# GNN residual LayerNorm: block-wise start-up of the x and weight splits, a Newton step on the reciprocal deviation, and a reordered last adjacency group

A Trainium2 kernel in raw Bass, reviewed for correctness before it was run.

## The reference

~~~python
import numpy as np
import jax
import jax.numpy as jnp
def _softmax(x, axis=-1):
    return jax.nn.softmax(x, axis=axis)
def _gelu(x):
    return jax.nn.gelu(x, approximate=True)
def _silu(x):
    return jax.nn.silu(x)
def _sigmoid(x):
    return jax.nn.sigmoid(x)
def _layernorm(x, axis=-1, eps=1e-05):
    m = jnp.mean(x, axis=axis, keepdims=True)
    v = jnp.var(x, axis=axis, keepdims=True)
    return (x - m) / jnp.sqrt(v + eps)
def _scatter_add(tgt, idx, src, axis=0):
    return tgt.at[idx].add(src)
def _segment_sum(src, seg, n):
    return jax.ops.segment_sum(src, seg, n)
kernel_name = 'mk_adj_resnorm_d1_adj_r2_8c7bab'
def setup_inputs(seed: int=0):
    np.random.seed(seed)
    _w = jnp.asarray
    def _rec_inputs():
        import jax
        import jax.numpy as jnp
        _gk = jax.random.key(seed)
        x = 7.22e-05 + 1 * jax.random.normal(jax.random.fold_in(_gk, 1), (4096, 512), jnp.float32)
        _a = jax.random.bernoulli(jax.random.fold_in(_gk, 2), 0.00195312, (4096, 4096))
        _a = jnp.logical_or(_a, jnp.swapaxes(_a, -1, -2))
        _a = jnp.logical_or(_a, jnp.eye(4096, dtype=bool))
        _af = _a.astype(jnp.float32)
        _af = _af * jax.random.uniform(jax.random.fold_in(_gk, 3), (4096, 4096), jnp.float32, 0.05, 1)
        adj = _af
        return (x, adj)
    x, adj = _rec_inputs()
    def _L0_gnn_setup():
        import jax, jax.numpy as jnp
        import numpy as np
        N = 4096
        IN_FEATURES = 512
        OUT_FEATURES = 512
        key = jax.random.key(seed)
        k_x, k_adj, k_w, k_b = jax.random.split(key, 4)
        x = jax.random.normal(k_x, (N, IN_FEATURES), dtype=jnp.float32)
        adj = jax.random.uniform(k_adj, (N, N), dtype=jnp.float32)
        stdv = 1.0 / np.sqrt(OUT_FEATURES)
        weight = jax.random.uniform(k_w, (IN_FEATURES, OUT_FEATURES), dtype=jnp.float32, minval=-stdv, maxval=stdv)
        bias = jax.random.uniform(k_b, (OUT_FEATURES,), dtype=jnp.float32, minval=-stdv, maxval=stdv)
        return {'x': x, 'adj': adj, 'weight': weight, 'bias': bias}
    _L0_gnn_all = _L0_gnn_setup()
    _L0_gnn_in = {k: v for k, v in _L0_gnn_all.items() if k in ('weight', 'bias')}
    del _L0_gnn_all
    return {'x': x, 'adj': adj, 'L0_gnn_weight': _L0_gnn_in['weight'], 'L0_gnn_bias': _L0_gnn_in['bias']}
def reference(x, adj, L0_gnn_weight, L0_gnn_bias):
    import jax
    import jax.numpy as jnp
    def _L0_gnn_ref(x, adj, weight, bias):
        import jax, jax.numpy as jnp
        import numpy as np
        N = 4096
        IN_FEATURES = 512
        OUT_FEATURES = 512
        support = jnp.matmul(x, weight)
        output = jnp.matmul(adj, support)
        return output + bias
    x = _layernorm(x + _L0_gnn_ref(x, adj, L0_gnn_weight, L0_gnn_bias), axis=-1)
    return x
_drawn_inputs = setup_inputs
def setup_inputs(seed=0):
    import zlib
    import numpy as np
    out = dict(_drawn_inputs(seed))
    spreads = {}
    factors = {'L0_gnn_bias': 3.97}
    for name, (base, spread) in spreads.items():
        noise = np.random.default_rng([zlib.crc32(name.encode()), seed]).standard_normal(out[name].shape)
        drawn = base * np.exp(spread * noise) if base else spread * noise
        out[name] = jnp.asarray(drawn.astype(out[name].dtype))
    for name, factor in factors.items():
        out[name] = (out[name] * factor).astype(out[name].dtype)
    return out
~~~

## The kernel before

This version passed the check below.

~~~python
import concourse.bass as bass
from concourse import mybir
from contextlib import ExitStack
P = 128
def gnn_residual_layernorm(nc: bass.Bass, x: bass.AP, xT: bass.AP, adjT: bass.AP, weight: bass.AP,
                           bias: bass.AP, out: bass.AP):
    fp32 = mybir.dt.float32
    fp32r = mybir.dt.float32r
    ALU = mybir.AluOpType
    ACT = mybir.ActivationFunctionType
    N, F = x.shape
    ROWS = adjT.shape[3]
    TILES = ROWS // P
    KB = adjT.shape[2]
    GROUPS = N // ROWS
    X_CHUNKS = F // P // KB
    A_CHUNKS = N // P // KB
    RAW = 4
    PARTS = 2
    XN = GROUPS * X_CHUNKS
    EPS = 1e-5
    DMA = 16
    assert X_CHUNKS == PARTS and A_CHUNKS % RAW == 0 and XN % RAW == 0 and F <= 512
    ctx = ExitStack()
    with ctx:
        def sb(name, shape, dt=fp32):
            return ctx.enter_context(nc.sbuf_tensor(name, shape, dt))
        def sem(name):
            return ctx.enter_context(nc.semaphore(name))
        raw = sb("raw", [P, RAW, KB, ROWS])
        hi = sb("hi", [P, PARTS, KB, ROWS], fp32r)
        lo = sb("lo", [P, PARTS, KB, ROWS], fp32r)
        w_hi = sb("w_hi", [P, F // P, F], fp32r)
        w_lo = sb("w_lo", [P, F // P, F], fp32r)
        s_hi = sb("s_hi", [P, N // P, F], fp32r)
        s_lo = sb("s_lo", [P, N // P, F], fp32r)
        bias_all = sb("bias_all", [P, F])
        rows = sb("rows", [P, 2, TILES, F])
        w_raw = rows[:, 0]
        stats = sb("stats", [P, TILES, 6])
        mean_var = sb("mean_var", [P, TILES, 2])
        std = sb("std", [P, TILES, 1])
        rstd = sb("rstd", [P, TILES, 1])
        eps = sb("eps", [P, 1])
        acc = ctx.enter_context(nc.psum_tensor("acc", [P, 2, TILES, F], fp32))
        w_landed = [sem(f"w_landed{c}") for c in range(X_CHUNKS)]
        raw_landed = [sem(f"raw_landed{r}") for r in range(RAW)]
        bias_landed = sem("bias_landed")
        x_landed = sem("x_landed")
        w_hi_ready = sem("w_hi_ready")
        w_lo_ready = sem("w_lo_ready")
        hi_ready = sem("hi_ready")
        lo_ready = sem("lo_ready")
        tiles_multiplied = sem("tiles_multiplied")
        s_hi_ready = sem("s_hi_ready")
        banks_drained = sem("banks_drained")
        residual_ready = sem("residual_ready")
        eps_ready = sem("eps_ready")
        var_ready = sem("var_ready")
        std_ready = sem("std_ready")
        rstd_ready = sem("rstd_ready")
        normalized = sem("normalized")
        stored = sem("stored")
        last_stored = sem("last_stored")
        x_rows = x.rearrange("(g p t) f -> g p t f", p=P, t=TILES)
        out_rows = out.rearrange("(g p t) f -> g p t f", p=P, t=TILES)
        w_rows = weight.rearrange("(b p) f -> p b f", p=P)
        def x_complete(g, t):
            return g * (X_CHUNKS * TILES) + ((X_CHUNKS - 1) * TILES + t + 1)
        def a_complete(g, t):
            return g * (A_CHUNKS * TILES) + ((XN + A_CHUNKS - 1) * TILES + t + 1)
        block = ctx.enter_context(nc.Block())
        @block.sync
        def _(sp):
            for c in range(X_CHUNKS):
                sp.dma_start(w_raw[:, c * KB:(c + 1) * KB], w_rows[:, c * KB:(c + 1) * KB]).then_inc(w_landed[c], DMA)
                sp.dma_start(raw[:, c], xT[c]).then_inc(raw_landed[c], DMA)
            for r in range(X_CHUNKS, RAW):
                sp.dma_start(raw[:, r], xT[r]).then_inc(raw_landed[r], DMA)
            with sp.Fori(1, XN // RAW) as q:
                for r in range(RAW):
                    sp.wait_ge(lo_ready, q * RAW + (r + 1 - RAW))
                    sp.dma_start(raw[:, r], xT[q * RAW + r]).then_inc(raw_landed[r], DMA)
            with sp.Fori(0, GROUPS * A_CHUNKS // RAW) as q:
                for r in range(RAW):
                    sp.wait_ge(lo_ready, q * RAW + (XN + r + 1 - RAW))
                    sp.dma_start(raw[:, r], adjT[q * RAW + r]).then_inc(raw_landed[r], DMA)
            g = GROUPS - 1
            for t in range(TILES):
                sp.wait_ge(normalized, g * TILES + t + 1)
                sp.dma_start(out_rows[g, :, t], rows[:, g % 2, t]).then_inc(last_stored, DMA)
            sp.wait_ge(last_stored, TILES * DMA)
        @block.gpsimd
        def _(pool):
            nc.gpsimd.memset(eps[:], EPS).then_inc(eps_ready, 1)
            pool.dma_start(bias_all[:], bias.unsqueeze(0).to_broadcast([P, F])).then_inc(bias_landed, DMA)
            pool.wait_ge(bias_landed, DMA)
            pool.wait_ge(w_lo_ready, X_CHUNKS)
            def prepare(g, slot):
                pool.dma_start(rows[:, slot], x_rows[g]).then_inc(x_landed, DMA)
                pool.wait_ge(x_landed, (g + 1) * DMA)
                for t in range(TILES):
                    last = nc.gpsimd.tensor_tensor(rows[:, slot, t], rows[:, slot, t], bias_all[:], ALU.add)
                last.then_inc(residual_ready, 1)
            def store(g, slot):
                pool.wait_ge(normalized, (g + 1) * TILES)
                pool.dma_start(out_rows[g], rows[:, slot]).then_inc(stored, DMA)
                pool.wait_ge(stored, (g + 1) * DMA)
            prepare(0, 0)
            prepare(1, 1)
            with pool.Fori(0, GROUPS // 2 - 1) as i:
                for h in range(2):
                    store(i * 2 + h, h)
                    prepare(i * 2 + (2 + h), h)
            store(GROUPS - 2, 0)
        @block.scalar
        def _(act):
            def split(base, slot, waits=True):
                act.wait_ge(raw_landed[slot], base * (DMA // RAW) + DMA)
                if waits:
                    act.wait_ge(tiles_multiplied, base * TILES + (slot + 1 - PARTS) * TILES)
                nc.scalar.activation(hi[:, slot % PARTS], raw[:, slot], ACT.Copy).then_inc(hi_ready, 1)
            def drain(g, half):
                for t in range(TILES):
                    act.wait_ge(tiles_multiplied, x_complete(g, t))
                    nc.scalar.activation(s_hi[:, g * TILES + t], acc[:, half, t], ACT.Copy).then_inc(s_hi_ready, 1)
            def tile_std(g, t):
                act.wait_ge(var_ready, g * TILES + (t + 1))
                nc.scalar.activation(std[:, t], mean_var[:, t, 1:2], ACT.Sqrt, bias=eps[:]).then_inc(std_ready, 1)
            for c in range(X_CHUNKS):
                act.wait_ge(w_landed[c], DMA)
                nc.scalar.activation(w_hi[:, c * KB:(c + 1) * KB], w_raw[:, c * KB:(c + 1) * KB],
                                     ACT.Copy).then_inc(w_hi_ready, 1)
                split(0, c, waits=False)
            for slot in range(X_CHUNKS, RAW):
                split(0, slot)
            drain(0, 0)
            with act.Fori(1, GROUPS // 2) as q:
                split(q * RAW, 0)
                split(q * RAW, 1)
                drain(q * 2 - 1, 1)
                split(q * RAW, 2)
                split(q * RAW, 3)
                drain(q * 2, 0)
            split(XN, 0)
            split(XN, 1)
            drain(GROUPS - 1, 1)
            split(XN, 2)
            split(XN, 3)
            with act.Fori(XN + RAW, XN + A_CHUNKS, RAW) as n:
                for slot in range(RAW):
                    split(n, slot)
            act.wait_ge(eps_ready, 1)
            with act.Fori(1, GROUPS) as g:
                first = g * A_CHUNKS + XN
                for slot in range(RAW):
                    split(first, slot)
                    if slot >= 1:
                        tile_std(g - 1, slot - 1)
                split(first + RAW, 0)
                tile_std(g - 1, TILES - 1)
                for slot in range(1, RAW):
                    split(first + RAW, slot)
                with act.Fori(2 * RAW, A_CHUNKS, RAW) as c:
                    for slot in range(RAW):
                        split(first + c, slot)
            for t in range(TILES):
                tile_std(GROUPS - 1, t)
        @block.vector
        def _(dve):
            def split(base, slot):
                dve.wait_ge(hi_ready, base + (slot + 1))
                nc.vector.tensor_tensor(lo[:, slot % PARTS], raw[:, slot], hi[:, slot % PARTS].bitcast(fp32),
                                        ALU.subtract).then_inc(lo_ready, 1)
            def drain(g, half):
                for t in range(TILES):
                    dve.wait_ge(s_hi_ready, g * TILES + (t + 1))
                    nc.vector.tensor_tensor(s_lo[:, g * TILES + t], acc[:, half, t],
                                            s_hi[:, g * TILES + t].bitcast(fp32),
                                            ALU.subtract).then_inc(banks_drained, 1)
            def norm(g, half, t):
                k = g * TILES + (t + 1)
                y = rows[:, half, t]
                if t == 0:
                    dve.wait_ge(residual_ready, g + 1)
                dve.wait_ge(tiles_multiplied, a_complete(g, t))
                nc.vector.tensor_tensor(y, acc[:, half, t], y, ALU.add).then_inc(banks_drained, 1)
                dve.wait_ge(banks_drained, k + GROUPS * TILES)
                nc.vector.bn_stats(stats[:, t], y)
                dve.drain()
                nc.vector.bn_aggr(mean_var[:, t], stats[:, t]).then_inc(var_ready, 1)
                dve.wait_ge(std_ready, k)
                nc.vector.reciprocal(rstd[:, t], std[:, t]).then_inc(rstd_ready, 1)
                dve.wait_ge(rstd_ready, k)
                nc.vector.tensor_scalar(y, y, mean_var[:, t, 0:1], rstd[:, t], ALU.subtract,
                                        ALU.mult).then_inc(normalized, 1)
            for c in range(X_CHUNKS):
                dve.wait_ge(w_hi_ready, c + 1)
                nc.vector.tensor_tensor(w_lo[:, c * KB:(c + 1) * KB], w_raw[:, c * KB:(c + 1) * KB],
                                        w_hi[:, c * KB:(c + 1) * KB].bitcast(fp32),
                                        ALU.subtract).then_inc(w_lo_ready, 1)
                split(0, c)
            for slot in range(X_CHUNKS, RAW):
                split(0, slot)
            drain(0, 0)
            with dve.Fori(1, GROUPS // 2) as q:
                split(q * RAW, 0)
                split(q * RAW, 1)
                drain(q * 2 - 1, 1)
                split(q * RAW, 2)
                split(q * RAW, 3)
                drain(q * 2, 0)
            split(XN, 0)
            split(XN, 1)
            drain(GROUPS - 1, 1)
            split(XN, 2)
            split(XN, 3)
            with dve.Fori(XN + RAW, XN + A_CHUNKS, RAW) as n:
                for slot in range(RAW):
                    split(n, slot)
            def group(g, done_half):
                first = g * A_CHUNKS + XN
                for slot in range(RAW):
                    split(first, slot)
                    if slot >= 1:
                        norm(g - 1, done_half, slot - 1)
                split(first + RAW, 0)
                norm(g - 1, done_half, TILES - 1)
                for slot in range(1, RAW):
                    split(first + RAW, slot)
                with dve.Fori(2 * RAW, A_CHUNKS, RAW) as c:
                    for slot in range(RAW):
                        split(first + c, slot)
            with dve.Fori(0, GROUPS // 2 - 1) as i:
                group(i * 2 + 1, 0)
                group(i * 2 + 2, 1)
            group(GROUPS - 1, 0)
            for t in range(TILES):
                norm(GROUPS - 1, 1, t)
        @block.tensor
        def _(pe):
            def chunk(n, slot, half, moving_hi, moving_lo, first, last):
                pe.wait_ge(lo_ready, n + 1)
                for t in range(TILES):
                    cut = slice(t * P, (t + 1) * P)
                    for b in range(KB):
                        start, stop = first and b == 0, last and b == KB - 1
                        nc.tensor.matmul(acc[:, half, t], hi[:, slot, b, cut], moving_hi(b), start=start, stop=False)
                        nc.tensor.matmul(acc[:, half, t], hi[:, slot, b, cut], moving_lo(b), start=False, stop=False)
                        mm = nc.tensor.matmul(acc[:, half, t], lo[:, slot, b, cut], moving_hi(b), start=False,
                                              stop=stop)
                    mm.then_inc(tiles_multiplied, 1)
            def x_group(g, half):
                for c in range(X_CHUNKS):
                    if isinstance(g, int) and g == 0:
                        pe.wait_ge(w_lo_ready, c + 1)
                    chunk(g * X_CHUNKS + c, c % PARTS, half, lambda b: w_hi[:, c * KB + b], lambda b: w_lo[:, c * KB + b],
                          c == 0, c == X_CHUNKS - 1)
            x_group(0, 0)
            x_group(1, 1)
            with pe.Fori(1, GROUPS // 2) as i:
                for half in range(2):
                    pe.wait_ge(banks_drained, i * (2 * TILES) + (half - 1) * TILES)
                    x_group(i * 2 + half, half)
            def a_group(g, half):
                n = g * A_CHUNKS + XN
                def a_chunk(c, slot, first, last):
                    pe.wait_ge(banks_drained, c * KB + KB)
                    chunk(n + c, slot, half, lambda b: s_hi[:, c * KB + b], lambda b: s_lo[:, c * KB + b], first, last)
                pe.wait_ge(banks_drained, (g + (GROUPS - 1)) * TILES)
                for slot in range(PARTS):
                    a_chunk(slot, slot, slot == 0, False)
                with pe.Fori(1, A_CHUNKS // PARTS - 1) as k:
                    for slot in range(PARTS):
                        a_chunk(k * PARTS + slot, slot, False, False)
                for slot in range(PARTS):
                    a_chunk(A_CHUNKS - PARTS + slot, slot, False, slot == PARTS - 1)
            with pe.Fori(0, GROUPS // 2) as i:
                for half in range(2):
                    a_group(i * 2 + half, half)
_OUTS = [((4096, 512), 'float32')]
def _chunks(a, kb=2, permute=False):
    import numpy as _np
    n, k = a.shape
    rows = 512
    if permute:
        v = a.reshape(n // rows, 128, rows // 128, k // (128 * kb), kb, 128).transpose(0, 3, 5, 4, 2, 1)
    else:
        v = a.reshape(n // rows, rows // 128, 128, k // (128 * kb), kb, 128).transpose(0, 3, 5, 4, 1, 2)
    return _np.ascontiguousarray(v).reshape(-1, 128, kb, rows)
def kernel(x, adj, L0_gnn_weight, L0_gnn_bias):
    import numpy as _np
    import concourse.bacc as _bacc
    from concourse import mybir as _mybir
    from concourse.bass_utils import run_bass_kernel_spmd as _run
    nc = _bacc.Bacc("TRN2", target_bir_lowering=False, num_devices=1)
    x, adj = _np.asarray(x), _np.asarray(adj)
    ins = {
        "x": _np.ascontiguousarray(x),
        "xT": _chunks(x),
        "adjT": _chunks(adj, permute=True),
        "weight": _np.ascontiguousarray(L0_gnn_weight),
        "bias": _np.ascontiguousarray(L0_gnn_bias),
    }
    arrays, args = {}, []
    for name, a in ins.items():
        arrays[f"in_{name}_dram"] = a
        args.append(nc.dram_tensor(f"in_{name}_dram", a.shape, _mybir.dt.from_np(a.dtype), kind="ExternalInput").ap())
    for i, (shape, dtype) in enumerate(_OUTS):
        dt = _mybir.dt.from_np(_np.dtype(dtype))
        args.append(nc.dram_tensor(f"out_{i}_dram", shape, dt, kind="ExternalOutput").ap())
    gnn_residual_layernorm(nc, *args)
    r = _run(nc, [arrays], core_ids=[0])
    return r.results[0]["out_0_dram"]
~~~

## The change

The change shortens both ends of the kernel. At the start, the first two x chunks and the weight arrive, are split into high and low parts, and are multiplied per 128-row block, with the weight split moved wholly to the vector engine. At the end, the last row group finishes its final two chunks tile by tile, so that normalization and stores of early tiles overlap the remaining matmuls. The inverse deviation gains one Newton step from `var_eps`, which also removes the `eps` tile and its semaphore.

~~~diff
--- before.py
+++ after.py
@@ -18,8 +18,9 @@
     RAW = 4
     PARTS = 2
     XN = GROUPS * X_CHUNKS
     EPS = 1e-5
+    RSTD_STEPS = 4
     DMA = 16
     assert X_CHUNKS == PARTS and A_CHUNKS % RAW == 0 and XN % RAW == 0 and F <= 512
     ctx = ExitStack()
     with ctx:
@@ -38,28 +39,32 @@
         rows = sb("rows", [P, 2, TILES, F])
         w_raw = rows[:, 0]
         stats = sb("stats", [P, TILES, 6])
         mean_var = sb("mean_var", [P, TILES, 2])
+        var_eps = sb("var_eps", [P, TILES, 1])
         std = sb("std", [P, TILES, 1])
         rstd = sb("rstd", [P, TILES, 1])
-        eps = sb("eps", [P, 1])
+        newton = sb("newton", [P, TILES, 1])
         acc = ctx.enter_context(nc.psum_tensor("acc", [P, 2, TILES, F], fp32))
-        w_landed = [sem(f"w_landed{c}") for c in range(X_CHUNKS)]
+        w_landed = [sem(f"w_landed{b}") for b in range(F // P)]
+        block_landed = [sem(f"block_landed{c}") for c in range(X_CHUNKS)]
         raw_landed = [sem(f"raw_landed{r}") for r in range(RAW)]
         bias_landed = sem("bias_landed")
         x_landed = sem("x_landed")
         w_hi_ready = sem("w_hi_ready")
         w_lo_ready = sem("w_lo_ready")
+        block_hi_ready = sem("block_hi_ready")
+        block_lo_ready = sem("block_lo_ready")
         hi_ready = sem("hi_ready")
         lo_ready = sem("lo_ready")
         tiles_multiplied = sem("tiles_multiplied")
         s_hi_ready = sem("s_hi_ready")
         banks_drained = sem("banks_drained")
         residual_ready = sem("residual_ready")
-        eps_ready = sem("eps_ready")
-        var_ready = sem("var_ready")
+        mean_var_ready = sem("mean_var_ready")
+        var_eps_ready = sem("var_eps_ready")
         std_ready = sem("std_ready")
-        rstd_ready = sem("rstd_ready")
+        rstd_steps = sem("rstd_steps")
         normalized = sem("normalized")
         stored = sem("stored")
         last_stored = sem("last_stored")
         x_rows = x.rearrange("(g p t) f -> g p t f", p=P, t=TILES)
@@ -67,15 +72,20 @@
         w_rows = weight.rearrange("(b p) f -> p b f", p=P)
         def x_complete(g, t):
             return g * (X_CHUNKS * TILES) + ((X_CHUNKS - 1) * TILES + t + 1)
         def a_complete(g, t):
+            if isinstance(g, int) and g == GROUPS - 1:
+                return (g * A_CHUNKS + XN + A_CHUNKS - PARTS) * TILES + PARTS * (t + 1)
             return g * (A_CHUNKS * TILES) + ((XN + A_CHUNKS - 1) * TILES + t + 1)
         block = ctx.enter_context(nc.Block())
         @block.sync
         def _(sp):
             for c in range(X_CHUNKS):
-                sp.dma_start(w_raw[:, c * KB:(c + 1) * KB], w_rows[:, c * KB:(c + 1) * KB]).then_inc(w_landed[c], DMA)
-                sp.dma_start(raw[:, c], xT[c]).then_inc(raw_landed[c], DMA)
+                for b in range(KB):
+                    w_block = c * KB + b
+                    landed = raw_landed[c] if b == KB - 1 else block_landed[c]
+                    sp.dma_start(raw[:, c, b], xT[c, :, b]).then_inc(landed, DMA)
+                    sp.dma_start(w_raw[:, w_block], w_rows[:, w_block]).then_inc(w_landed[w_block], DMA)
             for r in range(X_CHUNKS, RAW):
                 sp.dma_start(raw[:, r], xT[r]).then_inc(raw_landed[r], DMA)
             with sp.Fori(1, XN // RAW) as q:
                 for r in range(RAW):
@@ -91,12 +101,11 @@
                 sp.dma_start(out_rows[g, :, t], rows[:, g % 2, t]).then_inc(last_stored, DMA)
             sp.wait_ge(last_stored, TILES * DMA)
         @block.gpsimd
         def _(pool):
-            nc.gpsimd.memset(eps[:], EPS).then_inc(eps_ready, 1)
             pool.dma_start(bias_all[:], bias.unsqueeze(0).to_broadcast([P, F])).then_inc(bias_landed, DMA)
             pool.wait_ge(bias_landed, DMA)
-            pool.wait_ge(w_lo_ready, X_CHUNKS)
+            pool.wait_ge(w_lo_ready, F // P)
             def prepare(g, slot):
                 pool.dma_start(rows[:, slot], x_rows[g]).then_inc(x_landed, DMA)
                 pool.wait_ge(x_landed, (g + 1) * DMA)
                 for t in range(TILES):
@@ -114,25 +123,24 @@
                     prepare(i * 2 + (2 + h), h)
             store(GROUPS - 2, 0)
         @block.scalar
         def _(act):
-            def split(base, slot, waits=True):
+            def split(base, slot):
                 act.wait_ge(raw_landed[slot], base * (DMA // RAW) + DMA)
-                if waits:
-                    act.wait_ge(tiles_multiplied, base * TILES + (slot + 1 - PARTS) * TILES)
+                act.wait_ge(tiles_multiplied, base * TILES + (slot + 1 - PARTS) * TILES)
                 nc.scalar.activation(hi[:, slot % PARTS], raw[:, slot], ACT.Copy).then_inc(hi_ready, 1)
             def drain(g, half):
                 for t in range(TILES):
                     act.wait_ge(tiles_multiplied, x_complete(g, t))
                     nc.scalar.activation(s_hi[:, g * TILES + t], acc[:, half, t], ACT.Copy).then_inc(s_hi_ready, 1)
             def tile_std(g, t):
-                act.wait_ge(var_ready, g * TILES + (t + 1))
-                nc.scalar.activation(std[:, t], mean_var[:, t, 1:2], ACT.Sqrt, bias=eps[:]).then_inc(std_ready, 1)
-            for c in range(X_CHUNKS):
-                act.wait_ge(w_landed[c], DMA)
-                nc.scalar.activation(w_hi[:, c * KB:(c + 1) * KB], w_raw[:, c * KB:(c + 1) * KB],
-                                     ACT.Copy).then_inc(w_hi_ready, 1)
-                split(0, c, waits=False)
+                act.wait_ge(var_eps_ready, g * TILES + (t + 1))
+                nc.scalar.activation(std[:, t], var_eps[:, t], ACT.Sqrt).then_inc(std_ready, 1)
+            for c in range(X_CHUNKS):
+                for b in range(KB):
+                    landed, ready = (raw_landed, hi_ready) if b == KB - 1 else (block_landed, block_hi_ready)
+                    act.wait_ge(landed[c], DMA)
+                    nc.scalar.activation(hi[:, c, b], raw[:, c, b], ACT.Copy).then_inc(ready, 1)
             for slot in range(X_CHUNKS, RAW):
                 split(0, slot)
             drain(0, 0)
             with act.Fori(1, GROUPS // 2) as q:
@@ -149,9 +157,8 @@
             split(XN, 3)
             with act.Fori(XN + RAW, XN + A_CHUNKS, RAW) as n:
                 for slot in range(RAW):
                     split(n, slot)
-            act.wait_ge(eps_ready, 1)
             with act.Fori(1, GROUPS) as g:
                 first = g * A_CHUNKS + XN
                 for slot in range(RAW):
                     split(first, slot)
@@ -187,20 +194,38 @@
                 nc.vector.tensor_tensor(y, acc[:, half, t], y, ALU.add).then_inc(banks_drained, 1)
                 dve.wait_ge(banks_drained, k + GROUPS * TILES)
                 nc.vector.bn_stats(stats[:, t], y)
                 dve.drain()
-                nc.vector.bn_aggr(mean_var[:, t], stats[:, t]).then_inc(var_ready, 1)
+                nc.vector.bn_aggr(mean_var[:, t], stats[:, t]).then_inc(mean_var_ready, 1)
+                dve.wait_ge(mean_var_ready, k)
+                nc.vector.tensor_scalar(var_eps[:, t], mean_var[:, t, 1:2], EPS, None,
+                                        ALU.add).then_inc(var_eps_ready, 1)
+                done = g * (TILES * RSTD_STEPS) + t * RSTD_STEPS
                 dve.wait_ge(std_ready, k)
-                nc.vector.reciprocal(rstd[:, t], std[:, t]).then_inc(rstd_ready, 1)
-                dve.wait_ge(rstd_ready, k)
+                nc.vector.reciprocal(rstd[:, t], std[:, t]).then_inc(rstd_steps, 1)
+                dve.wait_ge(rstd_steps, done + 1)
+                nc.vector.tensor_scalar(newton[:, t], rstd[:, t], rstd[:, t], var_eps[:, t], ALU.mult,
+                                        ALU.mult).then_inc(rstd_steps, 1)
+                dve.wait_ge(rstd_steps, done + 2)
+                nc.vector.tensor_scalar(newton[:, t], newton[:, t], -0.5, 1.5, ALU.mult,
+                                        ALU.add).then_inc(rstd_steps, 1)
+                dve.wait_ge(rstd_steps, done + 3)
+                nc.vector.tensor_scalar(rstd[:, t], newton[:, t], rstd[:, t], None, ALU.mult).then_inc(rstd_steps, 1)
+                dve.wait_ge(rstd_steps, done + 4)
                 nc.vector.tensor_scalar(y, y, mean_var[:, t, 0:1], rstd[:, t], ALU.subtract,
                                         ALU.mult).then_inc(normalized, 1)
             for c in range(X_CHUNKS):
-                dve.wait_ge(w_hi_ready, c + 1)
-                nc.vector.tensor_tensor(w_lo[:, c * KB:(c + 1) * KB], w_raw[:, c * KB:(c + 1) * KB],
-                                        w_hi[:, c * KB:(c + 1) * KB].bitcast(fp32),
-                                        ALU.subtract).then_inc(w_lo_ready, 1)
-                split(0, c)
+                for b in range(KB):
+                    w_block = c * KB + b
+                    hi_done, lo_done = (hi_ready, lo_ready) if b == KB - 1 else (block_hi_ready, block_lo_ready)
+                    dve.wait_ge(hi_done, c + 1)
+                    nc.vector.tensor_tensor(lo[:, c, b], raw[:, c, b], hi[:, c, b].bitcast(fp32),
+                                            ALU.subtract).then_inc(lo_done, 1)
+                    dve.wait_ge(w_landed[w_block], DMA)
+                    nc.vector.tensor_copy(w_hi[:, w_block], w_raw[:, w_block]).then_inc(w_hi_ready, 1)
+                    dve.wait_ge(w_hi_ready, w_block + 1)
+                    nc.vector.tensor_tensor(w_lo[:, w_block], w_raw[:, w_block], w_hi[:, w_block].bitcast(fp32),
+                                            ALU.subtract).then_inc(w_lo_ready, 1)
             for slot in range(X_CHUNKS, RAW):
                 split(0, slot)
             drain(0, 0)
             with dve.Fori(1, GROUPS // 2) as q:
@@ -238,47 +263,71 @@
             for t in range(TILES):
                 norm(GROUPS - 1, 1, t)
         @block.tensor
         def _(pe):
-            def chunk(n, slot, half, moving_hi, moving_lo, first, last):
+            def products(t, b, slot, half, moving_hi, moving_lo, start, stop):
+                cut = slice(t * P, (t + 1) * P)
+                out_tile = acc[:, half, t]
+                nc.tensor.matmul(out_tile, hi[:, slot, b, cut], moving_hi, start=start, stop=False)
+                nc.tensor.matmul(out_tile, hi[:, slot, b, cut], moving_lo, start=False, stop=False)
+                return nc.tensor.matmul(out_tile, lo[:, slot, b, cut], moving_hi, start=False, stop=stop)
+            def x_chunk(n, c, half):
                 pe.wait_ge(lo_ready, n + 1)
                 for t in range(TILES):
-                    cut = slice(t * P, (t + 1) * P)
                     for b in range(KB):
-                        start, stop = first and b == 0, last and b == KB - 1
-                        nc.tensor.matmul(acc[:, half, t], hi[:, slot, b, cut], moving_hi(b), start=start, stop=False)
-                        nc.tensor.matmul(acc[:, half, t], hi[:, slot, b, cut], moving_lo(b), start=False, stop=False)
-                        mm = nc.tensor.matmul(acc[:, half, t], lo[:, slot, b, cut], moving_hi(b), start=False,
-                                              stop=stop)
-                    mm.then_inc(tiles_multiplied, 1)
-            def x_group(g, half):
-                for c in range(X_CHUNKS):
-                    if isinstance(g, int) and g == 0:
-                        pe.wait_ge(w_lo_ready, c + 1)
-                    chunk(g * X_CHUNKS + c, c % PARTS, half, lambda b: w_hi[:, c * KB + b], lambda b: w_lo[:, c * KB + b],
-                          c == 0, c == X_CHUNKS - 1)
-            x_group(0, 0)
-            x_group(1, 1)
+                        k = c * KB + b
+                        last = products(t, b, c, half, w_hi[:, k], w_lo[:, k], k == 0, k == F // P - 1)
+                    last.then_inc(tiles_multiplied, 1)
+            for c in range(X_CHUNKS):
+                for b in range(KB):
+                    k = c * KB + b
+                    pe.wait_ge(lo_ready if b == KB - 1 else block_lo_ready, c + 1)
+                    pe.wait_ge(w_lo_ready, k + 1)
+                    for t in range(TILES):
+                        last = products(t, b, c, 0, w_hi[:, k], w_lo[:, k], k == 0, k == F // P - 1)
+                        if b == KB - 1:
+                            last.then_inc(tiles_multiplied, 1)
+            for c in range(X_CHUNKS):
+                x_chunk(X_CHUNKS + c, c, 1)
             with pe.Fori(1, GROUPS // 2) as i:
                 for half in range(2):
                     pe.wait_ge(banks_drained, i * (2 * TILES) + (half - 1) * TILES)
-                    x_group(i * 2 + half, half)
-            def a_group(g, half):
+                    for c in range(X_CHUNKS):
+                        x_chunk(i * (2 * X_CHUNKS) + (half * X_CHUNKS + c), c, half)
+            def a_chunk(n, c, slot, half, first=False, last=False):
+                pe.wait_ge(lo_ready, n + 1)
+                pe.wait_ge(banks_drained, c * KB + KB)
+                for t in range(TILES):
+                    for b in range(KB):
+                        k = c * KB + b
+                        mm = products(t, b, slot, half, s_hi[:, k], s_lo[:, k], first and b == 0,
+                                      last and b == KB - 1)
+                    mm.then_inc(tiles_multiplied, 1)
+            def a_group(g, half, last_group=False):
                 n = g * A_CHUNKS + XN
-                def a_chunk(c, slot, first, last):
-                    pe.wait_ge(banks_drained, c * KB + KB)
-                    chunk(n + c, slot, half, lambda b: s_hi[:, c * KB + b], lambda b: s_lo[:, c * KB + b], first, last)
                 pe.wait_ge(banks_drained, (g + (GROUPS - 1)) * TILES)
                 for slot in range(PARTS):
-                    a_chunk(slot, slot, slot == 0, False)
-                with pe.Fori(1, A_CHUNKS // PARTS - 1) as k:
+                    a_chunk(n + slot, slot, slot, half, first=slot == 0)
+                with pe.Fori(1, A_CHUNKS // PARTS - 1) as i:
                     for slot in range(PARTS):
-                        a_chunk(k * PARTS + slot, slot, False, False)
-                for slot in range(PARTS):
-                    a_chunk(A_CHUNKS - PARTS + slot, slot, False, slot == PARTS - 1)
-            with pe.Fori(0, GROUPS // 2) as i:
+                        a_chunk(n + i * PARTS + slot, i * PARTS + slot, slot, half)
+                c = A_CHUNKS - PARTS
+                if not last_group:
+                    for slot in range(PARTS):
+                        a_chunk(n + (c + slot), c + slot, slot, half, last=slot == PARTS - 1)
+                    return
+                pe.wait_ge(lo_ready, n + A_CHUNKS)
+                for t in range(TILES):
+                    for slot in range(PARTS):
+                        for b in range(KB):
+                            k = (c + slot) * KB + b
+                            mm = products(t, b, slot, half, s_hi[:, k], s_lo[:, k], False, k == N // P - 1)
+                        mm.then_inc(tiles_multiplied, 1)
+            with pe.Fori(0, GROUPS // 2 - 1) as i:
                 for half in range(2):
                     a_group(i * 2 + half, half)
+            a_group(GROUPS - 2, 0)
+            a_group(GROUPS - 1, 1, last_group=True)
 _OUTS = [((4096, 512), 'float32')]
 def _chunks(a, kb=2, permute=False):
     import numpy as _np
     n, k = a.shape
~~~

## The check

The check is the build for the chip, then a run in the instruction-level simulator with its race detector on. The run must end, and the outputs must be finite and agree with the reference within bounds. The ways it can end:

A. it passes
B. a data race: two accesses to the same memory (SBUF, PSUM or DRAM) that nothing orders, a PSUM bank conflict among them
C. a semaphore race: a wait that different increments can meet, or an increment or clear that is not ordered with a wait and can change what the wait sees
D. deadlock or hang: instructions wait on each other for ever, whether the build finds the cycle, the simulator stops, or the run times out
E. NaN or inf turns up in an output or on the way
F. wrong values: finite, but they differ from the reference by more than the check allows
G. a read of memory that was never written or still holds another tile's data, or an access out of bounds
H. the build refuses the kernel: no space, an operand or instruction that the hardware rules do not allow, or a check of the builder such as low-precision accumulation
I. the chip stops the program with an error

## The review, before the run

With the given shapes, TILES=4, KB=2, GROUPS=8, X_CHUNKS=2, A_CHUNKS=16 and XN=16.

**Start-up loads.** Block 0 of chunk c raises `block_landed[c]` and block 1 raises `raw_landed[c]`. Each semaphore therefore has one 16-count transfer in flight, and ACT waits `landed[c]` at 16 for the matching block. After the first fill `raw_landed[c]` is 16, as before, so the later wait `base * (DMA // RAW) + DMA` still fits. Each weight block has its own `w_landed[w_block]`.

**Start-up splits.** Only block 1 raises `hi_ready` and `lo_ready`, so both stand at 2 after the first two chunks, as before. DVE waits `block_hi_ready` or `hi_ready` at c+1 before it reads `hi[:, c, b]`.

PE waits the matching low semaphore and `w_lo_ready` at k+1. `w_lo` follows `w_hi` behind `dve.wait_ge(w_hi_ready, w_block + 1)`, so that wait covers both weight parts.

**Reuse of `raw`, `hi`, `lo`, `w_raw`.** SP refills `raw[:, 0]` at `lo_ready` 1. DVE's block-0 read is earlier in the same in-order queue, and both ACT reads precede it through the hi semaphores. The passing version already relied on in-order completion, with one increment behind four Pool adds.

`split(0, 2)` waits `tiles_multiplied` at 4, which arrives only after all matmuls of chunk 0, both blocks. Pool overwrites `rows[:, 0]` only after `w_lo_ready` 4, the new total.

**PE start-up counts.** Increments happen only for `b == KB - 1`: 1..4 for c=0 and 5..8 for c=1. `x_complete(0, t)` is 5+t, which matches. Four accumulation groups are open at once, but each `acc[:, half, t]` is exactly one 2 KiB bank. The Trainium skill's PSUM page limits the clearing of accumulate bits to one bank, so the interleaving is harmless. `start` falls on k=0 and `stop` on the last product of k=3.

**Later x groups.** `x_chunk(i * (2 * X_CHUNKS) + (half * X_CHUNKS + c), c, half)` numbers chunks 4..15 with slot c equal to n%2. The bank waits are unchanged.

**Last adjacency group.** For g=7, n=128, and the wait `n + A_CHUNKS` is 144, the total of `lo_ready`. Splitting chunk 143 needs 568 tile counts, which is chunks 0..141. PE has issued all of those before the wait, so there is no cycle.

Eight increments follow in tile-major order, two per tile. `a_complete(7, t)` is 142·4 + 2(t+1), which matches, and it ends at 576. No split waits on a count inside those two chunks. The omitted `banks_drained` wait is covered by the 56 required at group entry, well above 32. The loop now runs groups 0..5, then 6 and 7 with halves 0 and 1. `norm(GROUPS - 1, 1, t)` passes an int, so the special formula applies there; g=6 keeps the ordinary one. DVE reads bank t while PE writes later banks.

**Normalization chain.** `mean_var_ready`, `var_eps_ready` and `std_ready` rise once per tile and are waited at k. `rstd_steps` rises four times per tile and is waited at done+1..done+4, with base 16g+4t. Every dependent DVE pair has a wait, as the skill's VectorE page requires for a same-engine read after write. ACT's next write of `std[:, t]` comes after the next `var_eps_ready`, hence after the old reciprocal. `var_eps` is overwritten only after `std_ready` showed that ACT had read it.

**Numerics.** r·(1.5 − 0.5·r²·v) is the correct step for v = var + eps. A constant row would still give a finite result.

**Operands and build.** The new tiles are `[P, TILES, 1]` and are sliced to `[P, 1]`. SBUF use is about 194 KiB per partition. `Sqrt` now uses the default zero bias, so dropping `eps_ready` loses nothing. The vector engine already wrote fp32r outputs for `lo` and `s_lo`.

**Least trusted place.** It is the weight split's `nc.vector.tensor_copy(w_hi[:, w_block], w_raw[:, w_block])`. If that copy did not round to fp32r, `w_lo` would be zero and precision would drop. The typed destination should make it a cast, as the skill's DMA page says of a float32r destination in a transfer. The second place is the mix of block and chunk semaphores, which closes by the counts above.

A 0.88, B 0.03, C 0.02, D 0.02, E 0.01, F 0.02, G 0.005, H 0.01, I 0.005.

Forecast: A

## The result

The version passed the check.

## Which parts matter

Each of these was run through the same check:

- the change without its part at lines 198 to 281 (from `dve.wait_ge(w_hi_ready, c + 1)`) of the kernel before: deadlocked ("DeadlockException: Deadlock detected! / simulate(): machine quiescent with 16 timeline(s) still parked — deadlock: /   core 0 I-1351: parked on SemWait { wait: SyncWait { sync_type: semaphore, id: 113, ant_name: Some("w_lo_ready"), wait_mode: sem_ge_imm, wait_value: Some(1), wait_reg: None }, receive_overhead_ns: 12 }")

## Why

**The run with a part left out.** That version restored the old vector start-up and the old PE code but kept the new `act` loop. The old vector loop begins with `dve.wait_ge(w_hi_ready, c + 1)`, ahead of the `w_lo` subtraction that raises `w_lo_ready`. The new ACT loop writes only `hi[:, c, b]`, so nothing raises `w_hi_ready`.

The first instruction of the old PE code is `pe.wait_ge(w_lo_ready, c + 1)`, with value 1 at c=0. PE therefore waits for an increment that stands behind the vector engine's own endless wait. The tool shows a park on `w_lo_ready` at 1; it does not name the engine, but Pool's wait there is for 4. In the full change the vector engine raises `w_hi_ready` itself, in `nc.vector.tensor_copy(w_hi[:, w_block], w_raw[:, w_block])`, before it waits on it. This run decides only that the weight split had to move on both engines at once.

**`w_raw` under `rows[:, 0]`.** Pool loads the first residual rows over the weight. Its wait became `pool.wait_ge(w_lo_ready, F // P)`, which is 4, after the last vector read of `w_raw`. Left at `X_CHUNKS`, it would pass at 2 with blocks 2 and 3 still to be read: a race (not run).

**Block and chunk counts.** In the start-up only the last block of a chunk raises `hi_ready`, `lo_ready` and `raw_landed`, so all three keep their old totals for the later loops. Block 0 has its own semaphores. Raising `lo_ready` for both blocks would let SP refill `raw[:, 0]` after block 0 alone (not run).

**Interleaved start on PE.** Four groups are open together, but each `acc[:, half, t]` is 512 fp32, one whole bank. A `start` in one therefore leaves the others' accumulate bits alone. Increments come only at `b == KB - 1`, giving 1 to 4 and then 5 to 8, which is what `x_complete(0, t)` = 5+t expects.

**Last group.** With n = 128, the ordinary chunks end at 141, so PE has raised `tiles_multiplied` to 142·4 = 568 before `pe.wait_ge(lo_ready, n + A_CHUNKS)`. ACT's split of chunk 143 asks for 560 + 2·4 = 568. The margin is zero, yet it closes. The same wait placed one chunk earlier in PE's order would stop PE at 564, and ACT would wait for ever (not run).

Each tile then adds two counts, so tile t is complete at 568 + 2(t+1), which is the special branch of `a_complete`. Had PE kept the old order, count 570 would arrive inside chunk 142, and the vector engine would read a bank before chunk 143 was added (not run). The opposite slip is milder: the old thresholds 573 to 576 lie at or above the new completion points, so they would only delay the reads.

**Normalization.** `rstd_steps` rises four times per tile from base 16g+4t, and each dependent step waits for done+1 to done+4. The first two Newton instructions form 1.5 − 0.5·r²·v, with v taken from `var_eps`, the same value ACT passes to `Sqrt`. The third multiplies by r. Using the bare variance there would pull the result away from the reference's `v + eps` (not run).

**Not settled.** No run leaves out the Newton step, and the run that restored PE's old last group hung in the start-up, so neither part was tested alone. Nothing shown says whether the kernel became faster, or how far the errors lie below the bound. The run does not show separately that the vector copy rounds into fp32r; it shows only that the final values agree.

## On a chip

The pass leaves open how accurate `Sqrt` and the fp32r split are on silicon, and whether the two ends of the kernel get shorter. The Trainium skill's ScalarE page measures sqrt errors up to 58 ULP for inputs in [1,2), which the Newton step should reduce; for the fp32r rounding and the speed, nothing shown gives an answer.

## The review in hindsight

The forecast was right. One step it rested on was counting the last group: "Splitting chunk 143 needs 568 tile counts, which is chunks 0..141", set against what PE has raised before its wait. That closes one place where a new wait could have made a cycle. The `w_lo_ready` total of 4 before Pool overwrites `rows[:, 0]` was also checked.

Two statements are looser than the code. "Every dependent DVE pair has a wait" is not exact: `bn_stats` and `bn_aggr` are separated by `dve.drain()`, unchanged from the passing version, and not by a semaphore.

For the weight copy, the review leaned on a rule about casting DMA transfers, which says nothing of a vector instruction. The closer support was in the earlier kernel: its vector subtractions already wrote fp32r tiles such as `lo` and `s_lo`, and its ACT copies wrote `hi`. Neither flaw changes the forecast.

## What to carry to other kernels

When a producer step moves from one engine to another, check that the semaphore it raised still has a source, and that on the engine which now raises it no wait for that increment stands ahead of it. The run with the vector and PE part left out hung for lack of that. When one transfer or loop is cut into blocks, recount every wait that counted the old units. When the order of a final group changes, change the producer's increments and the consumer's thresholds together, and work out both with numbers.
